# A change to a kernel

A Trainium2 kernel in Tile for eight cores. Each change is traced through the code before it is run; then its result is given, and at the end why.

## The inputs

From the reference program:

~~~python
kernel_name = 'mk_adaln_attn_ffn_d1_seqx_r2_7b9f08'
~~~

The reference program's inputs, by name, type and shape, before any split over the cores:

~~~text
x: bfloat16 [64, 128, 512]
cond_1024: bfloat16 [64, 512]
L0_cond_W_z: bfloat16 [512, 512]
L0_cond_U_z: bfloat16 [512, 512]
L0_cond_C_z: bfloat16 [512, 512]
L0_cond_b_z: bfloat16 [512]
L0_cond_W_r: bfloat16 [512, 512]
L0_cond_U_r: bfloat16 [512, 512]
L0_cond_C_r: bfloat16 [512, 512]
L0_cond_b_r: bfloat16 [512]
L0_cond_W: bfloat16 [512, 512]
L0_cond_U: bfloat16 [512, 512]
L0_cond_C: bfloat16 [512, 512]
L0_cond_b: bfloat16 [512]
L0_attn_W: bfloat16 [512, 512]
L0_attn_bias: bfloat16 [512]
L0_cond2_weight: bfloat16 [512, 512]
L0_ffn_W_r: bfloat16 [512, 512]
L0_ffn_W_k: bfloat16 [512, 512]
L0_ffn_W_v: bfloat16 [512, 512]
L0_ffn_mu_r: bfloat16 [512]
L0_ffn_mu_k: bfloat16 [512]
~~~

## The kernel

This version passes the check below.

~~~python
import numpy as np
from concourse import bass, mybir
F32 = mybir.dt.float32
BF16 = mybir.dt.bfloat16
ACTF = mybir.ActivationFunctionType
ALU = mybir.AluOpType
NCORES = 8
NB = 8
T = 128
D = 512
KT = 4
BLK = 16
NBLK = T // BLK
TOK = BLK * NB
GS = 8
NG = T // GS
CHUNKS = [(i * 8, 8) for i in range(15)] + [(120, 4), (124, 4)]
MTOK = 64
BUBBLE = 125
COST = {"pe": lambda c: 40 * c, "dve": lambda c: c, "act": lambda c: c, "pool": lambda c: 1000 * c}
LAT = {"pe": 180, "dve": 130, "act": 150, "pool": 130}
SCALE = float(1.0 / np.sqrt(np.float32(D)))
def input_shard_spec():
    return {
        "x": (("core_a", "core_b", "hbm"), None, None),
        "L0_cond_C_z": (None, ("core_a", "core_b", "hbm")),
        "L0_cond_C": (None, ("core_a", "core_b", "hbm")),
        "L0_cond_C_r": (None, ("core_a", "core_b", "hbm")),
    }
class Item:
    def __init__(self, eng, fn, deps=(), opens=False, closes=False, cost=1.0, late=False):
        self.eng, self.fn, self.deps = eng, fn, list(deps)
        self.opens, self.closes, self.cost, self.late = opens, closes, cost, late
        self.done, self.after, self.end = None, None, 0.0
def chain(items):
    for a, b in zip(items, items[1:]):
        b.after = a
    return items
class Fillers:
    def __init__(self, nbanks):
        self.todo = []
        self.slot = 0
        self.free = nbanks
        self.pending_free = []
        self.pool_free = 0.0
        self.credit = 0.0
    def add(self, items, front=False):
        self.todo = list(items) + self.todo if front else self.todo + list(items)
    def window(self, budget, force=False, late=True, lag=1):
        self.slot += 1
        still = []
        for s in self.pending_free:
            if s < self.slot:
                self.free += 1
            else:
                still.append(s)
        self.pending_free = still
        budget = dict(budget)
        clock = {"dve": 0.0, "act": 0.0}
        rest = []
        for it in self.todo:
            ok = budget.get(it.eng, 0) > 0 and (late or not it.late)
            ok = ok and all(d.done is not None and (force or d.done <= self.slot or (d.eng == it.eng and it.eng in clock))
                            for d in it.deps)
            ok = ok and (it.after is None or it.after.done is not None)
            if ok and it.opens and self.free == 0:
                ok = False
            if ok and it.eng in clock:
                start = max([clock[it.eng]] + [d.end + BUBBLE for d in it.deps if d.eng == it.eng and d.done == self.slot + lag])
                if start + it.cost > budget[it.eng]:
                    ok = False
            if not ok:
                rest.append(it)
                continue
            if it.opens:
                self.free -= 1
            it.fn()
            it.done = self.slot + lag
            if it.eng in clock:
                it.end = clock[it.eng] = start + it.cost
            elif it.eng == "pool":
                self.pool_free = max(self.pool_free, self.slot) + it.cost
                it.done = self.pool_free + 1
            else:
                budget[it.eng] -= it.cost
            if it.closes:
                self.pending_free.append(self.slot + lag - 1)
        self.todo = rest
        return budget
    def finish(self, items=None):
        while any(it.done is None for it in items) if items is not None else False:
            self.window({"pe": 10**6, "dve": 10**6, "act": 10**6, "pool": 10**6}, force=True)
    def drain(self):
        clock = {e: 0.0 for e in COST}
        banks = [0.0] * (self.free + len(self.pending_free))
        end, tail = {}, {}
        todo = self.todo
        for it in reversed(todo):
            own = tail.get(it, 0.0) + COST[it.eng](it.cost)
            for d in it.deps:
                tail[d] = max(tail.get(d, 0.0), own + LAT[d.eng])
            if it.after is not None:
                tail[it.after] = max(tail.get(it.after, 0.0), own)
        while todo:
            ready = []
            for i, it in enumerate(todo):
                if it.after is not None and it.after.done is None or any(d.done is None for d in it.deps):
                    continue
                if it.opens and not banks:
                    continue
                t = max([clock[it.eng]] + [end.get(d, 0.0) + LAT[d.eng] for d in it.deps])
                if it.opens:
                    t = max(t, min(banks))
                ready.append((t, i, it))
            first = min(ready, key=lambda r: r[0])
            near = [r for r in ready if r[2].eng == first[2].eng and r[0] <= first[0] + 100]
            t, i, it = max(near, key=lambda r: tail.get(r[2], 0.0))
            todo.pop(i)
            if it.opens:
                banks.remove(min(banks))
            it.fn()
            self.slot += 1
            it.done = self.slot
            clock[it.eng] = end[it] = t + COST[it.eng](it.cost)
            if it.closes:
                banks.append(end[it] + 100)
def kernel(tc, ins, outs):
    nc = tc.nc
    PE, ACT, DVE, POOL = (mybir.EngineType.PE, mybir.EngineType.Activation, mybir.EngineType.DVE,
                          mybir.EngineType.Pool)
    out = outs[0]
    x = ins["x"]
    with (
        tc.sbuf_pool(name="w", bufs=1) as wp,
        tc.sbuf_pool(name="work", bufs=2) as sp,
        tc.psum_pool(name="scanp", bufs=1) as pp,
        tc.psum_pool(name="fillp", bufs=3) as fp,
        tc.manual_schedule(engines={PE, ACT, DVE, POOL}),
    ):
        ident = wp.tile([128, 128], BF16, name="ident")
        nc.gpsimd.memset(ident[:], 0.0)
        nc.gpsimd.affine_select(out=ident[:], in_=ident[:], compare_op=ALU.not_equal, fill=1.0, base=0,
                                pattern=[[-1, 128]], channel_multiplier=1)
        warm = wp.tile([128, 1], F32, name="warm")
        nc.vector.memset(warm[:], 0.0)
        nc.scalar.activation(warm[:], warm[:], ACTF.Sigmoid)
        def load_x(c, q=nc.sync):
            t = sp.tile([128, D], BF16, name="xtok", bufs=NBLK)
            q.dma_start(out=t[:], in_=x[:, c * BLK:(c + 1) * BLK, :].rearrange("b t d -> t b d"))
            return t
        def load_w(key, q=nc.sync):
            t = wp.tile([128, KT, D], BF16, name="w_" + key)
            q.dma_start(out=t[:], in_=ins[key][:, :].rearrange("(k p) e -> p k e", p=128))
            return t
        def col(key):
            t = wp.tile([128, KT], BF16, name="c_" + key)
            nc.gpsimd.dma_start(out=t[:], in_=ins[key].rearrange("(j p) -> p j", p=128))
            return t
        SL = D // NCORES
        cond64 = wp.tile([64, D], BF16, name="cond64")
        nc.sync.dma_start(out=cond64[:], in_=ins["cond_1024"][:, :])
        Cs = []
        for key, qc in (("_r", nc.scalar), ("", nc.gpsimd), ("_z", nc.scalar)):
            t = wp.tile([128, KT, SL], BF16, name="C" + key)
            qc.dma_start(out=t[:], in_=ins["L0_cond_C" + key][:, :].rearrange("(p k) e -> p k e", p=128))
            Cs.append(t)
        brow = wp.tile([1, 3, D], BF16, name="brow")
        for gi, key in enumerate(("_r", "", "_z")):
            nc.scalar.dma_start(out=brow[:, gi, :], in_=ins["L0_cond_b" + key].rearrange("(o d) -> o d", o=1))
        ones = wp.tile([1, NB], BF16, name="ones")
        nc.vector.memset(ones[:], 1.0)
        xtok = {0: load_x(0)}
        Wz = load_w("L0_cond_W_z")
        W = load_w("L0_cond_W")
        pid = nc.sync.partition_id()
        cond = wp.tile([8, D], BF16, name="cond")
        nc.sync.dma_start(out=cond[:], in_=ins["cond_1024"][bass.ds(pid * NB, NB), :])
        zeros = wp.tile([128, D], BF16, name="zeros")
        nc.vector.memset(zeros[:], 0.0)
        selF = wp.tile([64, 192], F32, name="selF")
        nc.gpsimd.memset(selF[:], 0.0)
        nc.gpsimd.affine_select(out=selF[:], in_=selF[:], compare_op=ALU.not_equal, fill=1.0, base=64,
                                pattern=[[-1, 192]], channel_multiplier=1)
        onesq = wp.tile([128, 128], BF16, name="onesq")
        ltri = wp.tile([128, 128], BF16, name="ltri")
        banks = [pp.tile([128, 512], F32, name=f"scan{i}") for i in range(5)]
        X, Y = [b[:, :256] for b in banks[0:2]], [b[:, :256] for b in banks[2:4]]
        Z = [banks[4][:, 256 * i:256 * i + 256] for i in range(2)]
        zs = [wp.tile([128, 64], F32, name=f"zs{i}") for i in range(2)]
        d1 = [wp.tile([128, 64], F32, name=f"d1{i}") for i in range(2)]
        rs = [wp.tile([128, 32], F32, name=f"rs{i}") for i in range(2)]
        rh = [wp.tile([128, 192], BF16, name=f"rh{i}") for i in range(2)]
        for i in range(2):
            nc.vector.memset(rh[i][:, 32:], 0.0)
            nc.vector.memset(zs[i][:], 0.0)
        nc.vector.memset(d1[0][:], 0.0)
        vidT = wp.tile([128, KT, NB], BF16, name="vidT")
        V = [wp.tile([128, 2, 16], F32, name=f"V{i}") for i in range(3)]
        ysT = wp.tile([128, KT, NB], F32, name="ysT")
        ys2T = wp.tile([128, KT, NB], BF16, name="ys2T")
        dsum = wp.tile([128, KT, NB], F32, name="dsum")
        mhalf = wp.tile([128, KT, NB], F32, name="mhalf")
        dT = wp.tile([128, KT, NB], F32, name="dT")
        w2 = wp.tile([128, KT, D], BF16, name="w2")
        Wc = wp.tile([128, KT, D], BF16, name="Wc")
        fWrT = wp.tile([128, KT, D], BF16, name="fWrT")
        fWkT = wp.tile([128, KT, D], BF16, name="fWkT")
        fWvT = wp.tile([128, KT, D], BF16, name="fWvT")
        cumb = wp.tile([128, KT], F32, name="cumb")
        H = {}
        Hbuf = [wp.tile([128, BLK, 256], BF16, name=f"H{i}") for i in range(3)]
        E2 = wp.tile([128, KT, (T + 1) * NB], BF16, name="E2")
        def hview(s, lo, hi):
            return H[s // BLK][:, s % BLK, 2 * lo + 1:2 * hi:2]
        def mm(o, l, r, start, stop=False):
            return nc.tensor.matmul(o, l, r, start=start, stop=stop, skip_group_check=True)
        xT, carried, attn_last = {}, {}, {}
        ready, sent, final, delivered = {}, {}, {}, []
        oT = [wp.tile([128, KT, 128], BF16, name=f"oT{i}") for i in range(3)]
        def xT_items(c):
            st = {}
            def tr(k):
                def f():
                    if k == 0:
                        st["ps"] = fp.tile([128, KT, TOK], F32, name="fps")
                        xT[c] = sp.tile([128, KT, TOK], BF16, name="xT", bufs=4)
                    mm(st["ps"][:, k, :], xtok[c][:, k * 128:(k + 1) * 128], ident[:], k == 0, k == KT - 1)
                return f
            pe = chain([Item("pe", tr(k), opens=(k == 0), cost=2) for k in range(KT)])
            def ev(h):
                def f():
                    nc.vector.tensor_copy(xT[c][:, 2 * h:2 * h + 2, :], st["ps"][:, 2 * h:2 * h + 2, :])
                return f
            e = chain([Item("dve", ev(h), deps=pe, closes=(h == 1), cost=335) for h in range(2)])
            return pe + e
        def pre_items(g, lo=0, hi=2):
            i = g % 2
            def fx(bank, v):
                def f():
                    nc.scalar.copy(bank[:, 128 * lo:128 * hi].rearrange("p (s t e) -> p s t e", s=hi - lo, e=16),
                                   v[:, lo:hi].unsqueeze(2).broadcast_to([128, hi - lo, GS, 16]))
                return f
            def fz():
                nc.scalar.copy(Z[i][:, 0:256].rearrange("p (t e) -> p t e", e=32),
                               V[2][:].rearrange("p s e -> p (s e)").unsqueeze(1).broadcast_to([128, GS, 32]))
            return [Item("act", fz, cost=307, late=True), Item("act", fx(X[i], V[0]), cost=307), Item("act", fx(Y[i], V[1]), cost=307)]
        def xpart_dst(g, gate, j):
            i = g % 2
            if gate == 1:
                return Z[i][:, 0:256].rearrange("p (t j b) -> p j t b", j=4, b=NB)[:, j]
            off = 0 if gate == 0 else 128
            bank = X[i] if j < 2 else Y[i]
            return bank[:, off:off + 128].rearrange("p (t j b) -> p j t b", j=2, b=NB)[:, j % 2]
        def xpart_items(g, deps, gates=(1, 2, 0)):
            items = []
            pre = pre_items(g, 1 if 0 not in gates else 0, 2 if 2 in gates else 1)
            half = slice((g % 2) * 64, (g % 2) * 64 + 64)
            for gate in gates:
                wt = (Wr, Wz, W)[gate]
                for j in range(KT):
                    need = pre[0] if gate == 1 else pre[1 + j // 2]
                    for k in range(KT):
                        def f(gate=gate, wt=wt, j=j, k=k):
                            mm(xpart_dst(g, gate, j), wt[:, k, j * 128:(j + 1) * 128], xT[g // 2][:, k, half], False)
                        items.append(Item("pe", f, deps=list(deps) + [need], late=gate == 1))
            return (pre if 1 in gates else pre[1:]) + items
        def down_items(n):
            s0, nt = CHUNKS[n]
            ntok = nt * NB
            blk, o0 = s0 // BLK, s0 % BLK
            tsl = slice(o0 * NB, o0 * NB + ntok)
            esl = slice((s0 + 1) * NB, (s0 + 1) * NB + ntok)
            psl = slice(s0 * NB, s0 * NB + ntok)
            S = {}
            wide, narrow = 20 + 315 * ntok / 64, 70 + 132 * ntok / 64
            def t4(name, dt):
                t = sp.tile([128, KT, MTOK], dt, name=name, bufs=4)
                return t[:, :, :ntok]
            def tb(ap):
                return ap.rearrange("p k (t b) -> p k t b", b=NB)
            def bc(v):
                return v[:].unsqueeze(2).broadcast_to([128, KT, nt, NB])
            def mub(which):
                return mu[which][:].unsqueeze(2).broadcast_to([128, KT, ntok])
            def ew(eng, key, dt, cost, deps, f, closes=False):
                def g():
                    if key is not None:
                        S[key] = t4(key, dt)
                    f()
                return Item(eng, g, deps=deps, cost=cost, closes=closes)
            def tt(eng, key, dt, cost, deps, in0, in1, op, closes=False):
                e = nc.vector if eng == "dve" else nc.gpsimd
                return ew(eng, key, dt, cost, deps, lambda: e.tensor_tensor(out=S[key], in0=in0(), in1=in1(), op=op), closes)
            def mmgroup(key, lhs, rhs, deps):
                its = []
                for q in range(KT):
                    for k in range(KT):
                        def f(q=q, k=k):
                            if q == 0 and k == 0:
                                t = fp.tile([128, KT, 128], F32, name="fps")
                                S[key] = t[:, :, :ntok]
                            mm(S[key][:, q, :], lhs(q, k), rhs(k), q == 0 and k == 0, q == KT - 1 and k == KT - 1)
                        its.append(Item("pe", f, deps=deps, opens=(q == 0 and k == 0)))
                return chain(its)
            xb = tt("pool", "xb", F32, 0.5, ready["cumb"], lambda: xT[blk][:, :, tsl],
                    lambda: cumb[:].unsqueeze(2).broadcast_to([128, KT, ntok]), ALU.add)
            attn = mmgroup("attn", lambda q, k: Wc[:, k, q * 128:(q + 1) * 128],
                           lambda k: H[blk][:, o0:o0 + nt, 2 * k * NB + 1:2 * (k + 1) * NB:2], ready["Wc"])
            attn_last[n] = attn[-1]
            x1 = tt("dve", "x1", BF16, wide, attn + [xb], lambda: S["attn"], lambda: S["xb"], ALU.add, True)
            x1s = ew("dve", "x1s", BF16, narrow, [x1] + ready["vid"], lambda: nc.vector.tensor_tensor(
                out=tb(S["x1s"]), in0=tb(S["x1"]), in1=bc(vidT), op=ALU.mult))
            c2 = mmgroup("c2", lambda q, k: c2w[:, k, q * 128:(q + 1) * 128], lambda k: S["x1s"][:, k, :], [x1s])
            ed = ew("dve", None, None, wide, c2 + ready["dT"], lambda: nc.vector.tensor_tensor(
                out=tb(E2[:, :, esl]), in0=tb(S["c2"]), in1=bc(dT), op=ALU.mult), True)
            if n:
                ed.deps.append(carried[n - 1])
            carried[n] = ed
            df = tt("dve", "diff", BF16, narrow, [ed], lambda: E2[:, :, esl], lambda: E2[:, :, psl], ALU.subtract)
            m0 = tt("dve", "mixt0", BF16, narrow, [df], lambda: S["diff"], lambda: mub(0), ALU.mult)
            m1 = tt("dve", "xm0", BF16, narrow, [m0], lambda: S["mixt0"], lambda: E2[:, :, psl], ALU.add)
            r0 = tt("dve", "mixt1", BF16, narrow, [df], lambda: S["diff"], lambda: mub(1), ALU.mult)
            r1 = tt("dve", "xm1", BF16, narrow, [r0], lambda: S["mixt1"], lambda: E2[:, :, psl], ALU.add)
            kk = mmgroup("k", lambda q, k: fWkT[:, k, q * 128:(q + 1) * 128], lambda k: S["xm0"][:, k, :], [m1] + ready["fWk"])
            kr = ew("act", "kr", F32, wide, kk, lambda: nc.scalar.activation(S["kr"], S["k"], ACTF.Relu), True)
            sq = tt("dve", "ka", BF16, wide, [kr], lambda: S["kr"], lambda: S["kr"], ALU.mult)
            rr = mmgroup("r", lambda q, k: fWrT[:, k, q * 128:(q + 1) * 128], lambda k: S["xm1"][:, k, :], [r1] + ready["fWr"])
            sg = ew("act", "rt", F32, wide, rr, lambda: nc.scalar.activation(S["rt"], S["r"], ACTF.Sigmoid), True)
            vv = mmgroup("v", lambda q, k: fWvT[:, k, q * 128:(q + 1) * 128], lambda k: S["ka"][:, k, :], [sq] + ready["fWv"])
            vv[0].after = rr[-1]
            vr = tt("dve", "vr", BF16, wide, vv + [sg], lambda: S["v"], lambda: S["rt"], ALU.mult, True)
            pair = n < 12
            m, half = (n // 2, n % 2) if pair else (n - 6, 0)
            fi = ew("dve", None, None, narrow, [vr], lambda: nc.vector.tensor_tensor(
                out=oT[m % 3][:, :, half * MTOK:half * MTOK + ntok], in0=S["vr"], in1=S["x1"], op=ALU.add))
            fi.after = sent.get(m - 3)
            final[n] = fi
            body = ([xb] + attn + [x1, x1s] + c2 + [ed, df, m0, m1] + kk + [kr, r0, r1] + rr + [sq, sg] + vv + [vr, fi])
            if pair and half == 0:
                return body
            if pair:
                fins, os0, ont = [final[n - 1], fi], CHUNKS[n - 1][0], 2 * nt
            else:
                fins, os0, ont = [fi], s0, nt
            otok = ont * NB
            def tr(k):
                def f():
                    if k == 0:
                        S["op"] = fp.tile([128, KT, TOK], F32, name="fps")
                        S["mine"] = sp.tile([128, D], BF16, name="mine")
                    mm(S["op"][:, k, :], oT[m % 3][:, k, :], ident[:], k == 0, k == KT - 1)
                return f
            trs = chain([Item("pe", tr(k), deps=fins, opens=(k == 0), cost=2) for k in range(KT)])
            sent[m] = trs[-1]
            if pair:
                mines = [Item("act", lambda: nc.scalar.copy(S["mine"][:otok, :], S["op"][:otok].rearrange("p k t -> p (k t)")),
                              deps=trs, closes=True, cost=480)]
            else:
                def half_out(e, h):
                    def f():
                        src = S["op"][:otok, 2 * h:2 * h + 2].rearrange("p k t -> p (k t)")
                        dst = S["mine"][:otok, 256 * h:256 * h + 256]
                        nc.scalar.copy(dst, src) if e == "act" else nc.vector.tensor_copy(dst, src)
                    return f
                mines = [Item("act", half_out("act", 0), deps=trs, cost=270), Item("dve", half_out("dve", 1), deps=trs, closes=True, cost=335)]
                mines[1].after = mines[0]
            C = {}
            last = n == len(CHUNKS) - 1
            def enter():
                C["every"] = sp.tile([128, NCORES, D], BF16, name="every", bufs=4)
                C["ev"] = C["every"][:otok]
                C["cm"] = tc.collective(replica_groups=[list(range(8))], shared_outs=[C["ev"]], sems=1)
                C["cc"] = C["cm"].__enter__()
            def send():
                if not last:
                    enter()
                cc, ev = C["cc"], C["ev"]
                inc = cc.remote_dma_broadcast_einops(ev, S["mine"][:otok, :], remote_sem=cc.sems[0], repeat="R p f -> S p R f")
                cc.wait_inc(cc.sems[0], inc, acquire=[ev])
                C["cm"].__exit__(None, None, None)
                for t in range(ont):
                    q = nc.scalar if last and t % 2 else nc.sync
                    q.dma_start(out=out[:, os0 + t, :].rearrange("(r b) d -> b r d", b=NB),
                                in_=C["every"][t * NB:(t + 1) * NB, :, :])
            sd = Item("pool", send, deps=mines, cost=0.3)
            if last:
                en = Item("pool", enter, cost=0.7)
                en.after = delivered[-1]
                sd.deps.append(en)
                return body + trs + mines + [en, sd]
            if delivered:
                sd.after = delivered[-1]
            delivered.append(sd)
            return body + trs + mines + [sd]
        def const_items():
            items = []
            def wt(key, src, dst):
                ready[key] = []
                for k in range(KT):
                    S = {}
                    pe = []
                    for o in range(KT):
                        def f(o=o, k=k, S=S):
                            if o == 0:
                                S["p"] = fp.tile([128, KT, 128], F32, name="fps")
                            mm(S["p"][:, o, :], src[:, o, k * 128:(k + 1) * 128], ident[:], o == 0, o == KT - 1)
                        pe.append(Item("pe", f, opens=(o == 0), cost=2))
                    def g(k=k, S=S):
                        nc.scalar.copy(dst[:, k, :], S["p"][:].rearrange("p o d -> p (o d)"))
                    items.extend(chain(pe))
                    items.append(Item("act", g, deps=pe, closes=True, cost=500))
                    ready[key].append(items[-1])
            ready["Wc"] = []
            for h in range(KT):
                S = {}
                pe = []
                for q in range(KT):
                    for o in range(q + 1):
                        def f(q=q, o=o, h=h, S=S):
                            if q == 0:
                                S["p"] = fp.tile([128, 512], F32, name="fps")
                            mm(S["p"][:, q * 128:(q + 1) * 128], attnW[:, o, h * 128:(h + 1) * 128],
                               ltri[:] if o == q else onesq[:], q == 0, q == KT - 1 and o == q)
                        pe.append(Item("pe", f, opens=(q == 0), cost=2))
                def g(h=h, S=S):
                    nc.scalar.copy(Wc[:, h, :], S["p"][:])
                items.extend(chain(pe))
                items.append(Item("act", g, deps=pe, closes=True, cost=500))
                ready["Wc"].append(items[-1])
            Sb = {}
            pb = []
            for q in range(KT):
                for o in range(q + 1):
                    def f(q=q, o=o):
                        if q == 0:
                            Sb["p"] = fp.tile([128, KT], F32, name="fps")
                        mm(Sb["p"][:, q:q + 1], ltri[:] if o == q else onesq[:], abias[:, o:o + 1], q == 0, q == KT - 1 and o == q)
                    pb.append(Item("pe", f, opens=(q == 0)))
            items.extend(chain(pb))
            groups = {2: items}
            items = []
            groups[2].append(Item("dve", lambda: nc.vector.tensor_copy(cumb[:], Sb["p"][:]), deps=pb, closes=True, cost=100))
            ready["cumb"] = [groups[2][-1]]
            Sv = {}
            def vt(k):
                def f():
                    if k == 0:
                        Sv["p"] = fp.tile([128, KT, NB], F32, name="fps")
                    mm(Sv["p"][:, k, :], cond[:, k * 128:(k + 1) * 128], ident[:8, :8], k == 0, k == KT - 1)
                return f
            vpe = chain([Item("pe", vt(k), opens=(k == 0)) for k in range(KT)])
            def vev():
                nc.vector.tensor_copy(vidT[:], Sv["p"][:])
                nc.vector.tensor_scalar(out=ysT[:], in0=Sv["p"][:], scalar1=SCALE, scalar2=None, op0=ALU.mult)
            ve = Item("dve", vev, deps=vpe, closes=True, cost=200)
            vs = Item("dve", lambda: nc.vector.tensor_tensor(out=ys2T[:], in0=ysT[:], in1=ysT[:], op=ALU.mult), deps=[ve], cost=100)
            ready["vid"] = [vs]
            w2i = Item("pool", lambda: nc.gpsimd.tensor_tensor(out=w2[:], in0=c2w[:], in1=c2w[:], op=ALU.mult), cost=5)
            items.append(w2i)
            groups[3] = items
            items = []
            wt("fWk", fWk, fWkT)
            groups[4] = items
            items = vpe + [ve, vs]
            S = {}
            pe = []
            for j in range(KT):
                for k in range(KT):
                    def f(j=j, k=k):
                        if j == 0 and k == 0:
                            S["p"] = fp.tile([128, KT, NB], F32, name="fps")
                        mm(S["p"][:, j, :], w2[:, k, j * 128:(j + 1) * 128], ys2T[:, k, :], j == 0 and k == 0, j == 3 and k == 3)
                    pe.append(Item("pe", f, deps=[w2i, vs], opens=(j == 0 and k == 0)))
            items.extend(chain(pe))
            def g():
                nc.vector.tensor_scalar(out=dsum[:], in0=S["p"][:], scalar1=1e-8, scalar2=None, op0=ALU.add)
                nc.gpsimd.tensor_tensor(out=dT[:], in0=dsum[:], in1=mhalf[:], op=ALU.pow)
                nc.gpsimd.tensor_scalar(out=dT[:], in0=dT[:], scalar1=SCALE, scalar2=None, op0=ALU.mult)
            items.append(Item("dve", g, deps=pe, closes=True, cost=200))
            ready["dT"] = [items[-1]]
            wt("fWr", fWr, fWrT)
            wt("fWv", fWv, fWvT)
            groups[5] = items
            return groups
        cps = fp.tile([128, KT, 64], F32, name="fps")
        for k in range(KT):
            mm(cps[:, k, :], cond64[:, k::KT], ident[:64, :64], k == 0, k == KT - 1)
        condT = wp.tile([128, KT, 64], BF16, name="condT")
        nc.vector.tensor_copy(condT[:], cps[:])
        sps = fp.tile([64, 3, 64], F32, name="fps")
        for gi in range(3):
            for k in range(KT):
                mm(sps[:, gi, :], Cs[gi][:, k, :], condT[:, k, :], gi == 0 and k == 0, gi == 2 and k == KT - 1)
        nc.vector.memset(Hbuf[0][:, :4, 64:], 0.0)
        mineV = wp.tile([64, NCORES, 3 * NB], F32, name="mineV")
        nc.vector.tensor_copy(mineV[:].rearrange("p r (g b) -> p g r b", b=NB), sps[:].rearrange("p g (r b) -> p g r b", b=NB))
        recvV = wp.tile([64, NCORES, 3 * NB], F32, name="recvV")
        with tc.collective(replica_groups=[list(range(8))], shared_outs=[recvV[:]], sems=1) as cc:
            inc = cc.remote_dma_broadcast_einops(recvV[:], mineV[:], remote_sem=cc.sems[0], rearrange="R P S F -> S P R F")
            cc.wait_inc(cc.sems[0], inc, acquire=[recvV[:]])
        pq = nc.gpsimd
        Wr = load_w("L0_cond_W_r", pq)
        Ur = load_w("L0_cond_U_r", pq)
        Uz = load_w("L0_cond_U_z", pq)
        U = load_w("L0_cond_U", pq)
        attnW = load_w("L0_attn_W", pq)
        xtok[1] = load_x(1, pq)
        abias = col("L0_attn_bias")
        c2w = load_w("L0_cond2_weight", pq)
        nc.gpsimd.memset(onesq[:], 1.0)
        nc.gpsimd.memset(ltri[:], 0.0)
        nc.gpsimd.affine_select(out=ltri[:], in_=ltri[:], compare_op=ALU.is_gt, fill=1.0, base=0,
                                pattern=[[-1, 128]], channel_multiplier=1)
        nc.gpsimd.memset(mhalf[:], -0.5)
        fWk = load_w("L0_ffn_W_k", pq)
        mu = [col("L0_ffn_mu_k"), col("L0_ffn_mu_r")]
        fWr = load_w("L0_ffn_W_r", pq)
        fWv = load_w("L0_ffn_W_v", pq)
        for c in range(2, NBLK):
            xtok[c] = load_x(c, pq)
        for t in Hbuf[1:]:
            nc.gpsimd.memset(t[:, :, 64:], 0.0)
        nc.gpsimd.memset(E2[:, :, :NB], 0.0)
        for t in oT:
            nc.gpsimd.memset(t[:], 0.0)
        for bank in banks:
            mm(bank[:], zeros[:, :128], zeros[:], True, True)
        for it in xT_items(0):
            it.fn()
        vps = fp.tile([128, KT, 3 * NB], F32, name="fps")
        for gi in range(3):
            for j in range(KT):
                mm(vps[:, j, gi * NB:(gi + 1) * NB], brow[:, gi, j * 128:(j + 1) * 128], ones[:], gi == 0 and j == 0)
        mm(vps[:], selF[:, 64:192], recvV[:, 0::2, :], False)
        mm(vps[:], selF[:, 0:128], recvV[:, 1::2, :], False, True)
        nc.vector.tensor_copy(V[2][:].rearrange("p s (j b) -> p (s j) b", b=NB), vps[:, :, 2 * NB:])
        for h in range(2):
            nc.vector.tensor_copy(V[h][:].rearrange("p s (j b) -> p s j b", b=NB),
                                  vps[:, 2 * h:2 * h + 2, :2 * NB].rearrange("p j (s b) -> p s j b", b=NB))
        for it in xpart_items(0, [], (1, 2)):
            it.fn()
        nc.vector.memset(Hbuf[0][:, 4:, 64:], 0.0)
        fl = Fillers(3)
        starts = {s0 + nt: n for n, (s0, nt) in enumerate(CHUNKS)}
        must = []
        for s in range(T):
            g, tl, par = s // GS, s % GS, s % 2
            i = g % 2
            if s % BLK == 0:
                H[s // BLK] = Hbuf[(s // BLK) % 3]
                fl.finish([a for n, a in attn_last.items() if CHUNKS[n][0] // BLK <= s // BLK - 3])
            if tl == 0:
                fl.finish(must)
                front = []
                if s % BLK == 0 and s // BLK + 1 < NBLK:
                    c = s // BLK + 1
                    xt_its = xT_items(c)
                    front += xt_its if s else []
                if g + 1 < NG:
                    deps = xt_its if g % 2 == 1 else []
                    must = xpart_items(g + 1, deps)
                    front = must + front
                fl.add(front, front=True)
                if s == 0:
                    consts = const_items()
            if s in consts:
                fl.add(consts[s])
            if s == 2:
                fl.add(xt_its, front=True)
            if s in starts:
                fl.add(down_items(starts[s]))
            hs = s - 1
            rA, rB = X[i][:, tl * 16:tl * 16 + 16], Y[i][:, tl * 16:tl * 16 + 16]
            uA, uB = X[i][:, 128 + tl * 16:128 + tl * 16 + 16], Y[i][:, 128 + tl * 16:128 + tl * 16 + 16]
            zz = Z[i][:, tl * 32:tl * 32 + 32]
            def block(gate, wt, js, ks, src):
                for j in js:
                    if gate == 1:
                        bank, col0 = banks[4], 256 * i + tl * 32 + j * NB
                    else:
                        bank, col0 = banks[i if j < 2 else 2 + i], (64 * gate) + tl * 16 + (j % 2) * NB
                    wide = min(6 if gate == 2 else 4, (512 - col0) // NB)
                    dst = bank[:, col0:col0 + wide * NB].rearrange("p (w b) -> p w b", b=NB)
                    for k in ks:
                        mm(dst, wt[:, k, j * 128:(j + 1) * 128], src(k)[:, :wide], False, k == KT - 1)
            A, B, ALLT = (0, 1), (2, 3), (0, 1, 2, 3)
            if s > 0:
                hsrc = lambda k: H[hs // BLK][:, hs % BLK, :].rearrange(
                    "p (w e two) -> p w e two", w=4, two=2)[:, :, k * NB:(k + 1) * NB, 1]
                block(0, Ur, A, A, hsrc)
                block(0, Ur, B, A, hsrc)
                block(0, Ur, A, B, hsrc)
                block(0, Ur, B, B, hsrc)
                nc.scalar.activation(rs[par][:, 0:16], rA, ACTF.Sigmoid)
                nc.scalar.activation(rs[par][:, 16:32], rB, ACTF.Sigmoid)
                block(1, Uz, ALLT, ALLT, hsrc)
                nc.vector.tensor_tensor(out=rh[par][:, 0:16], in0=rs[par][:, 0:16], in1=hview(hs, 0, 16), op=ALU.mult)
                nc.vector.tensor_tensor(out=rh[par][:, 16:32], in0=rs[par][:, 16:32], in1=hview(hs, 16, 32), op=ALU.mult)
                fl.window({"pool": 2, "dve": 340, "act": 310}, late=False, lag=2)
            nc.scalar.activation(zs[par][:, 1::2], zz, ACTF.Sigmoid)
            if s > 0:
                nc.vector.scalar_tensor_tensor(out=d1[par][:, 1::2], in0=zs[par][:, 1::2], scalar=1.0,
                                               in1=hview(hs, 0, 32), op0=ALU.subtract, op1=ALU.mult)
            if s > 0:
                left = fl.window({"pe": 4}, late=False)
                usrc = lambda k: rh[par][:].rearrange("p (w e) -> p w e", w=6)[:, :, k * NB:(k + 1) * NB]
                block(2, U, A, A, usrc)
                block(2, U, A, B, usrc)
                block(2, U, B, A, usrc)
                block(2, U, B, B, usrc)
            nc.scalar.activation(d1[par][:, 0:32:2], uA, ACTF.Tanh, scale=-1.0)
            nc.scalar.activation(d1[par][:, 32:64:2], uB, ACTF.Tanh, scale=-1.0)
            for h in range(2):
                sl = slice(32 * h, 32 * h + 32)
                nc.vector.tensor_tensor_scan(H[s // BLK][:, s % BLK, sl], zs[par][:, sl], d1[par][:, sl], 0.0,
                                             ALU.mult, ALU.subtract)
            if s == 0:
                for it in xpart_items(0, [], (0,)):
                    it.fn()
            else:
                fl.window({"pe": 16 + left["pe"], "dve": 720, "act": 620, "pool": 2})
        fl.add(down_items(len(CHUNKS) - 1))
        fl.drain()
~~~

## The check

Each version is built for the chip and then run in the instruction-level simulator with its race detector on. The run must end, and the outputs must be finite and agree with the reference within bounds. A version can fail by a data race, a semaphore race, a deadlock, NaN or inf, wrong values, a read of memory that it has not written, or a refusal by the build. The simulator fills memory that was never written with NaN and refuses most reads of bytes that still belong to an earlier tile. Tile gives a tile its slot at its first write; tiles of one tag take their slots in the order in which the code first writes them, while other ready work may be reordered; a deadlock over slots is found when the kernel is built. The race detector takes semaphore waits and drains, with what follows from them, as order. Queue order serves between TensorE's matmuls and transposes, except in the row-tile case below; on another engine it does not order a compute instruction's write after an earlier compute instruction's read, whatever the distance. It also counts as data races, when nothing orders them, two engines on one PSUM bank and 32-partition quadrant, reads included; two matmuls from different row tiles of one tiling mode into one bank and quadrant; and two Pool instructions in which different Q7 cores both read or both write the same 16 partitions, the cores being counted from each operand's start partition. A wait on an engine's compute instruction covers its earlier compute instructions. Most reads of SBUF or PSUM bytes last written under another tensor's name are refused, padding included.

## Change 1, to the kernel above

~~~diff
--- before.py
+++ after.py
@@ -26,6 +26,10 @@
         "L0_cond_C_z": (None, ("core_a", "core_b", "hbm")),
         "L0_cond_C": (None, ("core_a", "core_b", "hbm")),
         "L0_cond_C_r": (None, ("core_a", "core_b", "hbm")),
+        "L0_attn_W": (None, "hbm"),
+        "L0_ffn_W_k": (("core_a", "core_b"), "hbm"),
+        "L0_ffn_W_r": (("core_a", "core_b"), "hbm"),
+        "L0_ffn_W_v": (("core_a", "core_b"), "hbm"),
     }
 class Item:
     def __init__(self, eng, fn, deps=(), opens=False, closes=False, cost=1.0, late=False):
@@ -181,8 +185,13 @@
         nc.gpsimd.memset(selF[:], 0.0)
         nc.gpsimd.affine_select(out=selF[:], in_=selF[:], compare_op=ALU.not_equal, fill=1.0, base=64,
                                 pattern=[[-1, 192]], channel_multiplier=1)
-        onesq = wp.tile([128, 128], BF16, name="onesq")
-        ltri = wp.tile([128, 128], BF16, name="ltri")
+        steps01 = wp.tile([128, 896], BF16, name="steps01")
+        nc.gpsimd.memset(steps01[:], 0.0)
+        nc.gpsimd.affine_select(out=steps01[:], in_=steps01[:], compare_op=ALU.is_gt, fill=1.0, base=384,
+                                pattern=[[-1, 896]], channel_multiplier=1)
+        ltri, onesq = steps01[:, 384:512], steps01[:, 512:640]
+        tri_own = wp.tile([128, 512], BF16, name="tri_own")
+        nc.sync.dma_start(out=tri_own[:], in_=steps01[:, bass.ds(pid // 2 * 128, 512)])
         banks = [pp.tile([128, 512], F32, name=f"scan{i}") for i in range(5)]
         X, Y = [b[:, :256] for b in banks[0:2]], [b[:, :256] for b in banks[2:4]]
         Z = [banks[4][:, 256 * i:256 * i + 256] for i in range(2)]
@@ -202,10 +211,12 @@
         mhalf = wp.tile([128, KT, NB], F32, name="mhalf")
         dT = wp.tile([128, KT, NB], F32, name="dT")
         w2 = wp.tile([128, KT, D], BF16, name="w2")
-        Wc = wp.tile([128, KT, D], BF16, name="Wc")
-        fWrT = wp.tile([128, KT, D], BF16, name="fWrT")
-        fWkT = wp.tile([128, KT, D], BF16, name="fWkT")
-        fWvT = wp.tile([128, KT, D], BF16, name="fWvT")
+        mineW = wp.tile([128, 4 * KT * SL], BF16, name="mineW")
+        allW = wp.tile([128, NCORES, 4 * KT * SL], BF16, name="allW")
+        WC, FK, FR, FV = 0, 1, 2, 3
+        def shared_w(which, q, k):
+            c = (which * 2 + k % 2) * 128
+            return allW[:, 2 * q + k // 2, c:c + 128]
         cumb = wp.tile([128, KT], F32, name="cumb")
         H = {}
         Hbuf = [wp.tile([128, BLK, 256], BF16, name=f"H{i}") for i in range(3)]
@@ -304,8 +315,8 @@
                 return chain(its)
             xb = tt("pool", "xb", F32, 0.5, ready["cumb"], lambda: xT[blk][:, :, tsl],
                     lambda: cumb[:].unsqueeze(2).broadcast_to([128, KT, ntok]), ALU.add)
-            attn = mmgroup("attn", lambda q, k: Wc[:, k, q * 128:(q + 1) * 128],
-                           lambda k: H[blk][:, o0:o0 + nt, 2 * k * NB + 1:2 * (k + 1) * NB:2], ready["Wc"])
+            attn = mmgroup("attn", lambda q, k: shared_w(WC, q, k),
+                           lambda k: H[blk][:, o0:o0 + nt, 2 * k * NB + 1:2 * (k + 1) * NB:2], ready["W"])
             attn_last[n] = attn[-1]
             x1 = tt("dve", "x1", BF16, wide, attn + [xb], lambda: S["attn"], lambda: S["xb"], ALU.add, True)
             x1s = ew("dve", "x1s", BF16, narrow, [x1] + ready["vid"], lambda: nc.vector.tensor_tensor(
@@ -321,12 +332,12 @@
             m1 = tt("dve", "xm0", BF16, narrow, [m0], lambda: S["mixt0"], lambda: E2[:, :, psl], ALU.add)
             r0 = tt("dve", "mixt1", BF16, narrow, [df], lambda: S["diff"], lambda: mub(1), ALU.mult)
             r1 = tt("dve", "xm1", BF16, narrow, [r0], lambda: S["mixt1"], lambda: E2[:, :, psl], ALU.add)
-            kk = mmgroup("k", lambda q, k: fWkT[:, k, q * 128:(q + 1) * 128], lambda k: S["xm0"][:, k, :], [m1] + ready["fWk"])
+            kk = mmgroup("k", lambda q, k: shared_w(FK, q, k), lambda k: S["xm0"][:, k, :], [m1] + ready["W"])
             kr = ew("act", "kr", F32, wide, kk, lambda: nc.scalar.activation(S["kr"], S["k"], ACTF.Relu), True)
             sq = tt("dve", "ka", BF16, wide, [kr], lambda: S["kr"], lambda: S["kr"], ALU.mult)
-            rr = mmgroup("r", lambda q, k: fWrT[:, k, q * 128:(q + 1) * 128], lambda k: S["xm1"][:, k, :], [r1] + ready["fWr"])
+            rr = mmgroup("r", lambda q, k: shared_w(FR, q, k), lambda k: S["xm1"][:, k, :], [r1] + ready["W"])
             sg = ew("act", "rt", F32, wide, rr, lambda: nc.scalar.activation(S["rt"], S["r"], ACTF.Sigmoid), True)
-            vv = mmgroup("v", lambda q, k: fWvT[:, k, q * 128:(q + 1) * 128], lambda k: S["ka"][:, k, :], [sq] + ready["fWv"])
+            vv = mmgroup("v", lambda q, k: shared_w(FV, q, k), lambda k: S["ka"][:, k, :], [sq] + ready["W"])
             vv[0].after = rr[-1]
             vr = tt("dve", "vr", BF16, wide, vv + [sg], lambda: S["v"], lambda: S["rt"], ALU.mult, True)
             pair = n < 12
@@ -382,7 +393,7 @@
                     q = nc.scalar if last and t % 2 else nc.sync
                     q.dma_start(out=out[:, os0 + t, :].rearrange("(r b) d -> b r d", b=NB),
                                 in_=C["every"][t * NB:(t + 1) * NB, :, :])
-            sd = Item("pool", send, deps=mines, cost=0.3)
+            sd = Item("pool", send, deps=mines, cost=3.0 if ont > 4 else 2.0)
             if last:
                 en = Item("pool", enter, cost=0.7)
                 en.after = delivered[-1]
@@ -394,39 +405,36 @@
             return body + trs + mines + [sd]
         def const_items():
             items = []
-            def wt(key, src, dst):
-                ready[key] = []
-                for k in range(KT):
-                    S = {}
-                    pe = []
-                    for o in range(KT):
-                        def f(o=o, k=k, S=S):
-                            if o == 0:
-                                S["p"] = fp.tile([128, KT, 128], F32, name="fps")
-                            mm(S["p"][:, o, :], src[:, o, k * 128:(k + 1) * 128], ident[:], o == 0, o == KT - 1)
-                        pe.append(Item("pe", f, opens=(o == 0), cost=2))
-                    def g(k=k, S=S):
-                        nc.scalar.copy(dst[:, k, :], S["p"][:].rearrange("p o d -> p (o d)"))
-                    items.extend(chain(pe))
-                    items.append(Item("act", g, deps=pe, closes=True, cost=500))
-                    ready[key].append(items[-1])
-            ready["Wc"] = []
-            for h in range(KT):
-                S = {}
-                pe = []
-                for q in range(KT):
-                    for o in range(q + 1):
-                        def f(q=q, o=o, h=h, S=S):
-                            if q == 0:
-                                S["p"] = fp.tile([128, 512], F32, name="fps")
-                            mm(S["p"][:, q * 128:(q + 1) * 128], attnW[:, o, h * 128:(h + 1) * 128],
-                               ltri[:] if o == q else onesq[:], q == 0, q == KT - 1 and o == q)
-                        pe.append(Item("pe", f, opens=(q == 0), cost=2))
-                def g(h=h, S=S):
-                    nc.scalar.copy(Wc[:, h, :], S["p"][:])
-                items.extend(chain(pe))
-                items.append(Item("act", g, deps=pe, closes=True, cost=500))
-                ready["Wc"].append(items[-1])
+            S = {}
+            def part(h, o):
+                def f():
+                    if h == 0 and o == 0:
+                        S["p0"] = fp.tile([128, 4, 128], F32, name="fps")
+                    mm(S["p0"][:, h, :], attnW[:, o, h * 128:(h + 1) * 128], tri_own[:, 128 * (3 - o):128 * (4 - o)],
+                       h == 0 and o == 0)
+                return f
+            def turn(gi, k):
+                def f():
+                    if gi == 1 and k == 0:
+                        S["p1"] = fp.tile([128, 4, 128], F32, name="fps")
+                    dst = S["p0"][:, 2 + k, :] if gi == 0 else S["p1"][:, (gi - 1) * 2 + k, :]
+                    mm(dst, fW[:, gi, k * 128:(k + 1) * 128], ident[:], gi == 1 and k == 0, k == 1 and gi != 1)
+                return f
+            def save(h):
+                def f():
+                    nc.scalar.copy(mineW[:, 512 * h:512 * h + 512], S[f"p{h}"][:].rearrange("p a b -> p (a b)"))
+                return f
+            def share():
+                with tc.collective(replica_groups=[list(range(8))], shared_outs=[allW[:]], sems=1) as cc:
+                    inc = cc.remote_dma_broadcast_einops(allW[:], mineW[:], remote_sem=cc.sems[0], repeat="R p f -> S p R f")
+                    cc.wait_inc(cc.sems[0], inc, acquire=[allW[:]])
+            pe0 = [Item("pe", part(h, o), opens=(h == 0 and o == 0), cost=2) for h in range(2) for o in range(KT)]
+            pe0 = chain(pe0 + [Item("pe", turn(0, k), cost=2) for k in range(2)])
+            pe1 = chain([Item("pe", turn(gi, k), opens=(gi == 1 and k == 0), cost=2) for gi in (1, 2) for k in range(2)])
+            saves = [Item("act", save(0), deps=pe0, closes=True, cost=500), Item("act", save(1), deps=pe1, closes=True, cost=500)]
+            sh = Item("pool", share, deps=saves, cost=10)
+            items.extend(pe0 + pe1 + saves + [sh])
+            ready["W"] = [sh]
             Sb = {}
             pb = []
             for q in range(KT):
@@ -434,7 +442,7 @@
                     def f(q=q, o=o):
                         if q == 0:
                             Sb["p"] = fp.tile([128, KT], F32, name="fps")
-                        mm(Sb["p"][:, q:q + 1], ltri[:] if o == q else onesq[:], abias[:, o:o + 1], q == 0, q == KT - 1 and o == q)
+                        mm(Sb["p"][:, q:q + 1], ltri if o == q else onesq, abias[:, o:o + 1], q == 0, q == KT - 1 and o == q)
                     pb.append(Item("pe", f, opens=(q == 0)))
             items.extend(chain(pb))
             groups = {2: items}
@@ -459,7 +467,6 @@
             items.append(w2i)
             groups[3] = items
             items = []
-            wt("fWk", fWk, fWkT)
             groups[4] = items
             items = vpe + [ve, vs]
             S = {}
@@ -478,8 +485,6 @@
                 nc.gpsimd.tensor_scalar(out=dT[:], in0=dT[:], scalar1=SCALE, scalar2=None, op0=ALU.mult)
             items.append(Item("dve", g, deps=pe, closes=True, cost=200))
             ready["dT"] = [items[-1]]
-            wt("fWr", fWr, fWrT)
-            wt("fWv", fWv, fWvT)
             groups[5] = items
             return groups
         cps = fp.tile([128, KT, 64], F32, name="fps")
@@ -503,19 +508,16 @@
         Ur = load_w("L0_cond_U_r", pq)
         Uz = load_w("L0_cond_U_z", pq)
         U = load_w("L0_cond_U", pq)
-        attnW = load_w("L0_attn_W", pq)
+        attnW = wp.tile([128, KT, 256], BF16, name="attnW")
+        pq.dma_start(out=attnW[:], in_=ins["L0_attn_W"][:, :].rearrange("(k p) e -> p k e", p=128))
+        fW = wp.tile([128, 3, 256], BF16, name="fW")
+        for gi, key in enumerate("krv"):
+            pq.dma_start(out=fW[:, gi, :], in_=ins["L0_ffn_W_" + key][:, :])
         xtok[1] = load_x(1, pq)
         abias = col("L0_attn_bias")
         c2w = load_w("L0_cond2_weight", pq)
-        nc.gpsimd.memset(onesq[:], 1.0)
-        nc.gpsimd.memset(ltri[:], 0.0)
-        nc.gpsimd.affine_select(out=ltri[:], in_=ltri[:], compare_op=ALU.is_gt, fill=1.0, base=0,
-                                pattern=[[-1, 128]], channel_multiplier=1)
         nc.gpsimd.memset(mhalf[:], -0.5)
-        fWk = load_w("L0_ffn_W_k", pq)
         mu = [col("L0_ffn_mu_k"), col("L0_ffn_mu_r")]
-        fWr = load_w("L0_ffn_W_r", pq)
-        fWv = load_w("L0_ffn_W_v", pq)
         for c in range(2, NBLK):
             xtok[c] = load_x(c, pq)
         for t in Hbuf[1:]:
~~~

### Trace

1. The diff in order.
   - `input_shard_spec` gains `L0_attn_W` (columns by `hbm`) and three FFN matrices (rows by `core_a, core_b`, columns by `hbm`).
   - `onesq` and `ltri` become slices of a new `steps01` [128, 896]. `tri_own` [128, 512] is filled by a sync DMA at offset `pid // 2 * 128`.
   - `Wc`, `fWrT`, `fWkT`, `fWvT` go. `mineW` [128, 1024], `allW` [128, 8, 1024] and `shared_w` come.
   - The four weight groups in `down_items` read `shared_w` and depend on `ready["W"]`.
   - The `sd` cost goes from 0.3 to 3.0 or 2.0.
   - `const_items` builds `p0` and `p1` (tag `fps`), two saves and a `share` collective; the `wt` calls go.
   - `attnW` shrinks to [128, 4, 256], `fW` [128, 3, 256] is new, and the old Pool memsets and loads go.

2. Shards. `x` and the `C` matrices are split by `("core_a", "core_b", "hbm")`. The kernel pairs that with `pid * NB` for `cond` and with rank r for `recvV`, so the shard index equals pid with `hbm` lowest. Core pid therefore holds row block q = pid // 2 and column half pid % 2. `L0_attn_W` is [512, 256] locally, and "(k p) e -> p k e" gives [128, 4, 256], the shape of `attnW`. Each FFN piece is [128, 256], the shape of `fW[:, gi, :]`. All are bf16 tiles loaded from Pool's queue as before.

3. `steps01`. The select keeps 0 where 384 + p - j > 0 and fills 1 elsewhere, so entries are 1 where j >= 384 + p. Columns 384:512 are 1 where j' >= p, which is the old `ltri` (base 0, p - j > 0 keeps 0). Columns from 512 are all ones, so `onesq` = 512:640 is right. Columns below 384 are zero.

4. `tri_own` on core q holds columns 128q to 128q + 512. For q = 0 that is 0:512; for q = 3 it is 384:896, ending exactly at the width. `part` uses block 3 - o, which is column 384 + 128(q - o). At o = q it is `ltri`, at o < q ones (q = 3, o = 0 gives 768:896), and at o > q zeros (q = 0, o = 3 gives 0:128). That reproduces the old sum over o <= q with exact zeros added. The DMA is issued by sync, where `pid` lives, and a DMA may read SBUF; the Pool writes to `steps01` precede it in the code and Tile draws the edge. `steps01` is never rewritten.

5. PSUM flags. `p0` receives h = 0, o = 0 with start, then seven more `part` matmuls, then `turn(0, 0)` and `turn(0, 1)`. Could h = 1, o = 0, which lacks start, accumulate stale data? The Trainium skill's PSUM page says a first matmul clears the bits over the whole 2 KiB bank on the written quadrants; M = 128 covers all four, so columns 128:512 are clear and their first matmul overwrites. Within h, o = 1..3 find the bit set and add. `p1` starts at gi = 1, k = 0 and its other three blocks overwrite likewise. Each tile is 4 x 128 x 4 = 2048 bytes, one bank.

6. Layout. `save(0)` writes `mineW` 0:512: attention h = 0, 1, then k-blocks at 256 and 384. `save(1)` writes 512:1024: r at 512 and 640, v at 768 and 896. `shared_w` takes c = (which * 2 + k % 2) * 128: WC 0/128, FK 256/384, FR 512/640, FV 768/896. All agree. The slot 2q + k // 2 names the core with row block q and column half k // 2. The old `fWkT[:, k, q*128:...]` was the transpose of rows q, columns k, which is what `turn` makes. The middle case k = 2, q = 1 reads slot 3, local block 0, as needed.

7. Closures. `const_items` binds `S = {}` twice in one function, and `part`, `turn`, `save` do not capture it by default argument. Does the second binding lose `p0`? Every `fn` runs after `const_items` returns, so all of them see the second dictionary. Its keys are `p0`, `p1` and `p`, which do not collide. This suspicion closes.

8. The share. `sh` depends on both saves, so `mineW` is fully written. The destination [128, 8, 1024] and source [128, 1024] fit `repeat="R p f -> S p R f"`, the same form as `send`. `cc.wait_inc(..., acquire=[allW[:]])` orders the PE readers, and every reader's item depends on `ready["W"]`. All eight parts are received before use, so no unwritten byte is read. `mineW` and `allW` are written once. Every `send` depends on an attention group that depends on `sh`, so the collectives keep one order on all cores, after the `recvV` one.

9. Can Pool stall before `sh`? `sh` is added at s = 2, and its needs are 14 matmuls at cost 2 and two ACT copies, none of which depends on Pool work after it. Banks: `pe0` and `pe1` open two of the three, and their closers depend only on their own matmuls. `fl.finish(must)` with force always advances them. `xb` items of later chunks wait for slots released by `x1` of an earlier chunk, whose attention follows `sh`; no circle appears.

10. Costs. Raising the `sd` cost moves `pool_free` and the drain clock only. In `drain`, could `mines` of a third message be emitted before the `sd` that frees its `mine` slot (bufs 2)? It could be emitted earlier, but that `sd` sits on Pool and needs only earlier `mines` and earlier Pool items, so Pool proceeds while ACT waits. `sd.after` and `en.after` keep the collective order. `every` has four slots and is released by the sync and scalar output DMAs. In the drain, scalar's share of those DMAs belongs to the last message only.

11. Removed items. No remaining line reads `ready["fWk"]`, `Wc` or `fWrT`. `groups[4]` is empty, and adding it is harmless. `abias` matmuls use `ltri` and `onesq` as slices without `[:]`, which are already access patterns. SBUF: four 4 KiB matrices leave against 16 KiB of `allW`, and the raw weights fall from 16 KiB to 3.5 KiB, so space drops.

12. Weighing. No fault emerged. The riskiest new access is PE's read of `allW`, written by remote cores; `cc.wait_inc(cc.sems[0], inc, acquire=[allW[:]])` together with `ready["W"] = [sh]` closes it. What remains uncertain is the new emission order under the changed costs and the runtime offset on an SBUF source. The forecast is a pass.

Verdict before the run: it passes the check (chance of passing: 82 in 100).

### Result

The version passed the check.

## Why change 1 passed

A near version was refused by the build:

~~~text
AssertionError: matmul: the stationary operand (lhsT) lowers to [[8192, 128], [1024, 2], [1, 64]], which must be a [K, M] pattern with exactly one free dimension (got 3 dims including the partition dim); slice or rearrange lhsT so its free dims merge (the compiler back end: "RHS AP can only have one free dimension")
~~~

From that version to this one (the hunks that bear on the fault; 2 others are left out):

~~~diff
--- before.py
+++ after.py
@@ -27,7 +27,8 @@
         "L0_cond_C": (None, ("core_a", "core_b", "hbm")),
         "L0_cond_C_r": (None, ("core_a", "core_b", "hbm")),
-        "L0_ffn_W_k": (("core_a", "core_b", "hbm"), None),
-        "L0_ffn_W_r": (("core_a", "core_b", "hbm"), None),
-        "L0_ffn_W_v": (("core_a", "core_b", "hbm"), None),
+        "L0_attn_W": (None, "hbm"),
+        "L0_ffn_W_k": (("core_a", "core_b"), "hbm"),
+        "L0_ffn_W_r": (("core_a", "core_b"), "hbm"),
+        "L0_ffn_W_v": (("core_a", "core_b"), "hbm"),
     }
 class Item:
@@ -190,6 +191,6 @@
                                 pattern=[[-1, 896]], channel_multiplier=1)
         ltri, onesq = steps01[:, 384:512], steps01[:, 512:640]
-        tri_own = wp.tile([128, 448], BF16, name="tri_own")
-        nc.sync.dma_start(out=tri_own[:], in_=steps01[:, bass.ds(pid * SL, 448)])
+        tri_own = wp.tile([128, 512], BF16, name="tri_own")
+        nc.sync.dma_start(out=tri_own[:], in_=steps01[:, bass.ds(pid // 2 * 128, 512)])
         banks = [pp.tile([128, 512], F32, name=f"scan{i}") for i in range(5)]
         X, Y = [b[:, :256] for b in banks[0:2]], [b[:, :256] for b in banks[2:4]]
@@ -215,6 +216,6 @@
         WC, FK, FR, FV = 0, 1, 2, 3
         def shared_w(which, q, k):
-            c = (which * KT + k) * SL
-            return allW[:, 2 * q:2 * q + 2, c:c + SL]
+            c = (which * 2 + k % 2) * 128
+            return allW[:, 2 * q + k // 2, c:c + 128]
         cumb = wp.tile([128, KT], F32, name="cumb")
         H = {}
@@ -409,6 +410,6 @@
                 def f():
                     if h == 0 and o == 0:
-                        S["p0"] = fp.tile([128, 2 * KT, SL], F32, name="fps")
-                    mm(S["p0"][:, h, :], attnW[:, o, h * 128:(h + 1) * 128], tri_own[:, 128 * (3 - o):128 * (3 - o) + SL],
+                        S["p0"] = fp.tile([128, 4, 128], F32, name="fps")
+                    mm(S["p0"][:, h, :], attnW[:, o, h * 128:(h + 1) * 128], tri_own[:, 128 * (3 - o):128 * (4 - o)],
                        h == 0 and o == 0)
                 return f
@@ -416,7 +417,7 @@
                 def f():
                     if gi == 1 and k == 0:
-                        S["p1"] = fp.tile([128, 2 * KT, SL], F32, name="fps")
-                    dst = S["p0"][:, KT + k, :] if gi == 0 else S["p1"][:, (gi - 1) * KT + k, :]
-                    mm(dst, fW[:, gi, k * 128:(k + 1) * 128], ident[:SL, :SL], gi == 1 and k == 0, k == KT - 1 and gi != 1)
+                        S["p1"] = fp.tile([128, 4, 128], F32, name="fps")
+                    dst = S["p0"][:, 2 + k, :] if gi == 0 else S["p1"][:, (gi - 1) * 2 + k, :]
+                    mm(dst, fW[:, gi, k * 128:(k + 1) * 128], ident[:], gi == 1 and k == 0, k == 1 and gi != 1)
                 return f
             def save(h):
~~~

The likeliest break was the stationary operand that `mm` takes from `shared_w`. The rule comes from the message: lhsT must be a [K, M] pattern with exactly one free dimension.

The near version returned `allW[:, 2 * q:2 * q + 2, c:c + SL]`. `allW` is [128, 8, 1024], so this lowers to partition step 8192, then [1024, 2] and [1, 64]. The two 64-column halves come from two cores' slots 1024 elements apart and cannot merge. That is the printed pattern, and only `shared_w` makes it; which of its four uses was met first is not named, likely `attn`.

This version returns `allW[:, 2 * q + k // 2, c:c + 128]`: one slot, 128 adjacent elements, one free dimension.

The regrouping behind it must match. Each core now holds a 256-column half (`"hbm"`) of all four matrices, with all rows of `L0_attn_W` but only a row block of 128 (`pid // 2`) of each FFN matrix. `part` gives two 128-wide blocks from `tri_own` columns `128 * (3 - o):128 * (4 - o)`. `turn` puts the FFN transposes in the remaining blocks. `c = (which * 2 + k % 2) * 128` reads them back: 0 to 255 attention, 256 to 511 k, 512 to 767 r, 768 to 1023 v. Readers wait through `cc.wait_inc(..., acquire=[allW[:]])`, which orders this core's later accesses of that buffer.

On a chip. No chip run of this version is shown, and a pass in the simulator leaves that open.

The trace in hindsight. Step 6 decided the values, tracing slot and column of every block. No step tested the number of free dimensions of the new lhsT, which is what the near version broke.

Step 9: "`fl.finish(must)` with force always advances them" is false; `finish` runs no window once all of `must` is done, and the ordinary windows also place the items. Step 10: the cost "moves `pool_free` and the drain clock only" is false; it also enters `tail`, the priority that `drain` picks by.

Step 2's shard order was inferred from `cond` and `recvV`; the result settles it, along with the runtime offset on an SBUF source and the emission order doubted in step 12. The count of 14 matmuls and the 3.5 KiB hold.

To carry over. When matmul weights move into a buffer gathered from several cores, lower each new lhsT slice to its steps and counts: without `perf_mode=DoubleRow`, it must have one free dimension, so its M columns must lie at one constant step (`cond64[:, k::KT]` is a stepped case that builds). Here that means keeping each block inside one core's slot, with the producers regrouped to match.
